# A change to a kernel

A Trainium2 kernel in raw Bass. Each change is traced through the code before it is run; then its result is given, and at the end why.

## The inputs

The reference program's inputs, by name, type and shape:

~~~text
L0_attn_x: float32 [2, 1024, 256]
L0_attn_W_key: float32 [64, 256]
L0_attn_W_value: float32 [64, 256]
L0_attn_W_output: float32 [256, 64]
L0_attn_W_shift: float32 [256, 256]
L0_attn_gate: float32 [256]
L0_attn_time_decay: float32 [64]
L0_attn_time_first: float32 [64]
L0_attn_ln_gamma: float32 [256]
L0_attn_ln_beta: float32 [256]
L0_ffn_W0: float32 [1024, 256]
L0_ffn_bias0: float32 [1024]
L0_ffn_W1: float32 [256, 1024]
L0_ffn_bias1: float32 [256]
L1_attn_Wq: float32 [256, 256]
L1_attn_bq: float32 [256]
L1_attn_Wk: float32 [256, 256]
L1_attn_bk: float32 [256]
L1_attn_Wv: float32 [256, 256]
L1_attn_bv: float32 [256]
L1_attn_Wo: float32 [256, 256]
L1_attn_bo: float32 [256]
L1_ffn_gate_w: float32 [8, 256]
L1_ffn_expert_fc1: float32 [8, 176, 256]
L1_ffn_expert_fc2: float32 [8, 176, 256]
L1_ffn_expert_proj: float32 [8, 256, 176]
L1_ffn_shared_fc1: float32 [704, 256]
L1_ffn_shared_fc2: float32 [704, 256]
L1_ffn_shared_proj: float32 [256, 704]
L1_ffn_shared_gate_w: float32 [1, 256]
~~~

## The kernel

This version passes the check below. Parts that the changes do not touch are left out, as marked.

~~~python
from contextlib import ExitStack
import math
import numpy as np
import concourse.bass as bass
from concourse import mybir
F32, F16 = mybir.dt.float32, mybir.dt.float16
ALU, ACT, AX = mybir.AluOpType, mybir.ActivationFunctionType, mybir.AxisListType
P = 128
B, T, D = 2, 1024, 256
KD = D // P
GT = 4
GW = GT * P
NG = B * T // GW
FF = 1024
FC = FF // P
NST = 64
NE, FE, FS = 8, 176, 704
FM = NE * FE + FS
MC = -(-FM // P)
ML = FM - (MC - 1) * P
NR = NE + 1
# ... lines 22 to 32 stand in the diff
WS = 2.0 ** 8
US = 2.0 ** 4
CS = 2.0 ** 8
SEL = US / (WS * CS)
# ... lines 37 to 45 left out
O_PR = O_F2 + KD * FM
O_AQ = O_PR + MC * D
O_AK = O_AQ + KD * D
O_AV = O_AK + KD * D
O_AO = O_AV + KD * D
# ... lines 51 to 57 stand in the diff
S_B0, S_LW, S_U, S_BQ, S_BK = 0, FC, FC + 1, FC + 2, FC + 4
SCOLS = FC + 6
R_B1, R_G, R_GAM, R_BET, R_BV, R_BO = range(6)
def block_kernel(nc, x_in, w_in, small_in, rows_in, ident_in, sel_in, order_in, masks_in, alibi_in, out):
    ctx = ExitStack()
    with ctx:
        def sb(name, shape, dt):
            return ctx.enter_context(nc.sbuf_tensor(name, shape, dt))
        def sem(name):
            return ctx.enter_context(nc.semaphore(name))
        shared = sb("shared", [P, SHARED // 4], F32)
        def part_of_shared():
            at = [0]
            def part(name, shape, dt):
# ... lines 72 to 74 left out
                assert at[0] <= SHARED, (name, at[0])
# ... lines 76 to 82 left out
        wkv_part, moe_part, att_part = part_of_shared(), part_of_shared(), part_of_shared()
# ... lines 84 to 91 left out
        ve = sb("ve", [P, GT], F32)
        rstd = sb("rstd", [P, GT], F32)
# ... lines 94 to 98 left out
        small = sb("small", [P, SCOLS], F32)
        rows = sb("rows", [P, 6, D], F32)
        ident = sb("ident", [P, P], F16)
# ... lines 102 to 104 left out
        hT = sb("hT", [P, FC, GW], F16)
# ... lines 106 to 129 left out
        zh = wkv_part("zh", [P, GT, D], F16)
        zl = wkv_part("zl", [P, GT, D], F16)
        zTh = wkv_part("zTh", [P, KD, GW], F16)
        zTl = wkv_part("zTl", [P, KD, GW], F16)
        ka = wkv_part("ka", [NST, GW], F32)
        ev = wkv_part("ev", [NST, GW], F32)
        zve = sb("zve", [P, GT], F32)
        zrstd = sb("zrstd", [P, GT], F32)
        kb = wkv_part("kb", [NST, GW], F32)
        wkv = wkv_part("wkv", [NST, GW], F32)
        decay = sb("decay", [NST, 1], F32)
        decayw = wkv_part("decayw", [NST, GW], F32)
        nu = sb("nu", [NST, 1], F32)
# ... lines 143 to 163 stand in the diff
        low_banks = [ctx.enter_context(nc.psum_tensor(f"bank{i}", [P, 512], F32)) for i in range(2)]
        mid = ctx.enter_context(nc.psum_tensor("mid", [P, 4, 512], F32))
        bank = [low_banks[0][:], low_banks[1][:]] + [mid[:, i, :] for i in range(4)]
        ybank = ctx.enter_context(nc.psum_tensor("ybank", [P, 2, 512], F32))
        tp = bank[0].bitcast(F16).rearrange("p (k c) -> p k c", k=KD)
        order4 = order[:].unsqueeze(1).to_broadcast([P, GT, NE])
        tp2 = bank[1].bitcast(F16).rearrange("p (k c) -> p k c", k=KD)
# ... lines 171 to 177 left out
        x_done = sem("x_done")
# ... lines 179 to 181 left out
        ve_done = sem("ve_done")
        rstd_done = sem("rstd_done")
# ... lines 184 to 238 left out
        p32_done = sem("p32_done")
        ph_done = sem("ph_done")
        pl_done = sem("pl_done")
# ... lines 242 to 251 stand in the diff
        mt_ready = sem("mt_ready")
        mT_done = sem("mT_done")
        st_ready = sem("st_ready")
        exp_done = sem("exp_done")
        pv_done = sem("pv_done")
# ... lines 257 to 259 left out
        att_done = sem("att_done")
        ah_done = sem("ah_done")
        al_done = sem("al_done")
        ath_ready = sem("ath_ready")
        atl_ready = sem("atl_ready")
# ... lines 265 to 273 stand in the diff
        def tiles(g, t=0, n=GT):
            return bass.ds(g * GT + t, n)
        def W(parts, col, n, rows_=P):
            return parts[0:rows_, col:col + n]
        def row(i, n):
            return rows[:, i:i + 1, :].to_broadcast([P, n, D])
        def pe_transpose_high(pe, n):
            pe.wait_ge(nh_done, n + 1)
            for t in range(GT):
                for k in range(KD):
                    last = nc.tensor.transpose(tp[:, k, t * P:(t + 1) * P], nh[:, t, k * P:(k + 1) * P], ident[:])
            last.then_inc(th_ready, 1)
        def pe_transpose_low(pe, n, ns):
            pe.wait_ge(nl_done, ns + 1)
            pe.wait_ge(xTh_done, n + 1)
            for t in range(GT):
                for k in range(KD):
                    last = nc.tensor.transpose(tp[:, k, t * P:(t + 1) * P], nl[:, t, k * P:(k + 1) * P], ident[:])
# ... lines 292 to 306 left out
        def pe_ffn(pe, n, f, g, steps):
# ... lines 308 to 315 left out
            def project(c):
                pe.wait_ge(gelu_done, FC * f + c + 1)
                if c == 0:
                    pe.wait_ge(x_done, n + 1)
# ... lines 320 to 336 left out
        def pe_moe(pe, n, ns, m, g, steps):
# ... lines 338 to 351 left out
            def project(c):
                rows_ = P if c < MC - 1 else ML
                pe.wait_ge(ul_done, MC * m + c + 1)
                if c == 0:
                    pe.wait_ge(x_done, n + 1)
# ... lines 357 to 375 left out
        def pe_wkv(pe, n, ns, q, b):
            pe.wait_ge(xTh_done, n + 2)
            pe.wait_ge(xTl_done, ns + 2)
            for j in range(2):
                if j == 0:
                    pe.wait_ge(x_done, n + 1)
# ... lines 382 to 410 left out
            for j in range(2):
                pe.wait_ge(stl_done, q + j + 1)
                if j == 1:
                    pe.wait_ge(x_done, n + 2)
# ... lines 415 to 420 left out
        def act_round(act, n):
# ... lines 422 to 424 left out
            nc.scalar.copy(nh[:], n32[:]).then_inc(nh_done, 1)
        def act_high_out(act, n, g):
            act.wait_ge(th_ready, n + 1)
            nc.scalar.copy(xTh[:, :, tokens(g)], tp).then_inc(xTh_done, 1)
# ... lines 429 to 431 left out
        def act_routes_out(act, m):
            act.wait_ge(ct_ready, m + 1)
            nc.scalar.copy(cT[:], tp[0:2 * NR, 0, :]).then_inc(cT_done, 1)
        def act_weights(act, r):
            for j in range(RING):
                act.wait_ge(w_in_done[j], 16 * (r + 1))
                nc.scalar.activation(wh[:, bass.ds((RING * r + j) * WCH, WCH)], stage[:, j, :], ACT.Copy,
                                     scale=WS).then_inc(w_high, 1)
        def act_ffn(act, f, steps):
            for c in range(FC):
                act.wait_ge(h_ready, FC * f + c + 1)
                nc.scalar.activation(hT[:, c, :], bank[2 + c % 4], ACT.Gelu, bias=small[:, S_B0 + c:S_B0 + c + 1],
                                     scale=1 / WS).then_inc(gelu_done, 1)
                for step in steps.get(c, ()):
                    step(act)
        def act_moe(act, m, steps):
            for c in range(MC):
                rows_ = P if c < MC - 1 else ML
                act.wait_ge(h1_ready, MC * m + c + 1)
                nc.scalar.activation(sg[0:rows_, c % 2, :], bank[2 + c % 2][0:rows_, :], ACT.Silu,
                                     scale=1 / WS).then_inc(silu_done, 1)
                act.wait_ge(u32_done, MC * m + c + 1)
                nc.scalar.copy(uh[0:rows_, c % 2, :], u32[0:rows_, c % 2, :]).then_inc(uh_done, 1)
                for step in steps.get(c, ()):
                    step(act)
        def act_wkv(act, q):
            for j in range(2):
# ... lines 459 to 461 left out
                nc.scalar.copy(zh[:], zn[:]).then_inc(zh_done, 1)
# ... lines 463 to 465 left out
                nc.scalar.copy(zTh[:], tp2).then_inc(zTh_done, 1)
            for j in range(2):
                act.wait_ge(kv_ready, q + j + 1)
                nc.scalar.activation(ka[:], bank[2 + j][0:NST, :], ACT.Exp, scale=-1 / WS).then_inc(ek_done, 1)
# ... lines 470 to 472 left out
                nc.scalar.copy(sth[:, j, :], st32[:, j, :]).then_inc(sth_done, 1)
# ... lines 474 to 476 left out
        def dve_moments(dve, n, g, first=False):
            dve.wait_ge(x_done, 1 if first else n - 2)
# ... lines 479 to 482 left out
            dve.sem_inc(wait_carrier, 1)
# ... lines 484 to 487 left out
            nc.vector.tensor_scalar(ve[:], mv[:, :, 1], EPS, None, ALU.add).then_inc(ve_done, 1)
        def dve_scale(dve, n, g):
            dve.wait_ge(rstd_done, n + 1)
# ... lines 491 to 504 left out
        def dve_skip(dve, n, j):
            dve.wait_ge(n32_done, n + 1)
            nc.vector.tensor_tensor(R[:, j, :, :], n32[:], omg[:].unsqueeze(1).to_broadcast([P, GT, D]),
                                    ALU.mult).then_inc(R_done, 1)
        def dve_routes(dve, m):
# ... lines 510 to 539 left out
            nc.vector.tensor_tensor(s1[:], s1[:], s2[:], ALU.add).then_inc(rt_sel, 1)
            nc.vector.tensor_scalar(comb[:, :, NE:NR], er[:, :, NE:NR], 1.0, None, ALU.add).then_inc(rt_sel, 1)
# ... lines 542 to 545 left out
            nc.vector.tensor_scalar(comb[:, :, NE:NR], er[:, :, NE:NR], CS, None, ALU.mult).then_inc(comb_done, 1)
# ... lines 547 to 558 left out
        def dve_ffn_sum(dve, n, f, g):
            dve.wait_ge(y_ready, n + 1)
            for h in range(2):
                nc.vector.scalar_tensor_tensor(t16[:, h, :].rearrange("p (t d) -> p t d", t=2),
                                               ybank[:, h, :].rearrange("p (t d) -> p t d", t=2), 1 / WS,
                                               row(R_B1, 2), ALU.mult, ALU.add).then_inc(t16_done, 1)
# ... lines 565 to 569 left out
            last.then_inc(x_done, 1)
        def dve_sum(dve, n, g, factor):
# ... lines 572 to 576 left out
            last.then_inc(x_done, 1)
        def dve_moe(dve, m, steps):
            for c in range(MC):
# ... lines 580 to 582 left out
                nc.vector.tensor_tensor(pr[0:rows_, c % 2, :], bank[4 + c % 2][0:rows_, :], sg[0:rows_, c % 2, :],
                                        ALU.mult).then_inc(pr_done, 1)
                dve.wait_ge(pr_done, MC * m + c + 1)
                nc.vector.tensor_tensor(u32[0:rows_, c % 2, :], bank[1][0:rows_, :], pr[0:rows_, c % 2, :],
                                        ALU.mult).then_inc(u32_done, 1)
                for step in steps.get(c, ()):
                    step(dve)
        def dve_wkv(dve, n, q, b):
            for j in range(2):
# ... lines 592 to 598 left out
                nc.vector.tensor_tensor(z[:], z[:], R[:, j, :, :], ALU.add).then_inc(wk_step, 1)
# ... lines 600 to 604 left out
                dve.sem_inc(wait_carrier, 1)
# ... lines 606 to 609 left out
                nc.vector.tensor_scalar(zve[:], mv[:, :, 1], EPS, None, ALU.add).then_inc(zve_done, 1)
# ... lines 611 to 630 left out
            for j in range(2):
                dve.wait_ge(ek_done, q + j + 1)
                nc.vector.tensor_scalar(kb[:], ka[:], 1.0, None, ALU.add).then_inc(wk2_step, 1)
# ... lines 634 to 636 left out
                nc.vector.scalar_tensor_tensor(wkv[:], bank[4 + j][0:NST, :], 1 / WS, ev[:], ALU.mult,
                                               ALU.mult).then_inc(wk2_step, 1)
                dve.wait_ge(wk2_step, 2 * (q + j) + 2)
                nc.vector.tensor_tensor_scan(st32[:, j, :], decayw[:], wkv[:],
                                             0.0 if j == 0 else st32[:, 0, GW - 1:GW], ALU.mult,
                                             ALU.add).then_inc(st_done, 1)
                dve.wait_ge(sth_done, q + j + 1)
                nc.vector.tensor_tensor(stl[:, j, :], st32[:, j, :], sth[:, j, :], ALU.subtract).then_inc(stl_done, 1)
            for j in range(2):
                dve_sum(dve, n + j, 2 * b + j, 1 / WS)
        def pool_root(pool, n, src, dst, src_done, dst_done):
            pool.wait_ge(src_done, n + 1)
            nc.gpsimd.tensor_tensor(dst[:], src[:], mhalf[:], ALU.pow).then_inc(dst_done, 1)
        def pool_moe(pool, m, steps):
            for c in range(MC):
                rows_ = P if c < MC - 1 else ML
                pool.wait_ge(uh_done, MC * m + c + 1)
                nc.gpsimd.tensor_tensor(ul[0:rows_, c % 2, :], u32[0:rows_, c % 2, :], uh[0:rows_, c % 2, :],
                                        ALU.subtract).then_inc(ul_done, 1)
                for step in steps.get(c, ()):
# ... lines 657 to 667 stand in the diff
        def pe_qkv(pe, n, ns, a, g):
            pe.wait_ge(xTh_done, n + 1)
            pe.wait_ge(xTl_done, ns + 1)
            for i, off in enumerate((O_AQ, O_AK)):
                for m in range(KD):
# ... lines 673 to 675 left out
                    for k in range(KD):
                        for j, (ws, xs) in enumerate(((wh, xTh), (wh, xTl), (wl, xTh))):
                            last = nc.tensor.matmul(bank[2 + o % 2], W(ws, off + k * D + m * P, P),
# ... lines 679 to 682 left out
            pe.wait_ge(v_done, a + 1)
            for t in range(GT):
                for j, (xs, ws) in enumerate(((xTh, wh), (xTh, wl), (xTl, wh))):
                    for k in range(KD):
                        last = nc.tensor.matmul(ybank[:, t // 2, (t % 2) * D:(t % 2 + 1) * D], xs[:, k, tokens(g, t, P)],
# ... lines 688 to 690 left out
        def act_qkv(act, a):
            for o in range(4):
                act.wait_ge(qk_ready, 4 * a + o + 1)
                act.wait_ge(pl_done, 4 * a + o + 1)
                q = o < 2
                m = o % 2
                nc.scalar.activation(p32[:, o % 2, :], bank[2 + o % 2], ACT.Identity,
# ... lines 698 to 779 stand in the diff
                                        skip_group_check=True)
            last.then_inc(st_ready, 1)
        def act_exp(act, u, s):
            c0 = span(s)
            act.wait_ge(pv_done, NS * u + s + 1)
            for j in range(QH):
                e = QH * s + j
                act.wait_ge(st_ready, QH * NS * u + e + 1)
                nc.scalar.activation(prob_t[:, s % 2, j, c0:512], bank[e % 2][:, c0:512], ACT.Exp,
                                     scale=1 / SS).then_inc(exp_done, 1)
        def pe_values(pe, u, par, s):
            qc, kt = STEPS[s]
            c0 = span(s)
# ... lines 793 to 799 stand in the diff
        def act_out(act, u, i):
            act.wait_ge(pv_done, NS * u + (HALF, NS)[i] + 2)
            nc.scalar.copy(o32, ybank[:, 0, :]).then_inc(o32_done, 1)
        def pe_out(pe, u, i):
            pe.wait_ge(o32_done, 2 * u + i + 1)
            for t in range(GT):
                last = nc.tensor.transpose(ybank[:, 1, t * P:(t + 1) * P], o32[:, t * P:(t + 1) * P], ident32[:])
            last.then_inc(ot_ready, 1)
        def dve_out(dve, u, i):
            dve.wait_ge(ot_ready, 2 * u + i + 1)
            ot = ybank[:, 1, :].rearrange("p (t j c) -> p t j c", t=GT, j=QH)
            nc.vector.reciprocal(rec[:], ot[:, :, :, DH]).then_inc(rec_done, 1)
            dve.wait_ge(rec_done, 2 * u + i + 1)
            dst = att[:, bass.ds(u * TT + (QC - 1 - i) * GT, GT), :].rearrange("p t (j c) -> p t j c", j=QH)
# ... lines 814 to 855 stand in the diff
            for t in range(GT):
                for k in range(KD):
                    last = nc.tensor.transpose(tp[:, k, t * P:(t + 1) * P], nh[:, t, k * P:(k + 1) * P], ident[:])
# ... lines 859 to 861 left out
            for t in range(GT):
                for k in range(KD):
                    last = nc.tensor.transpose(tp[:, k, t * P:(t + 1) * P], nl[:, t, k * P:(k + 1) * P], ident[:])
            last.then_inc(atl_ready, 1)
            pe.wait_ge(aTl_done, a + 1)
            pe.wait_ge(x_done, n + 1)
            for t in range(GT):
                for j, (xs, ws) in enumerate(((xTh, wh), (xTh, wl), (xTl, wh))):
                    for k in range(KD):
                        last = nc.tensor.matmul(ybank[:, t // 2, (t % 2) * D:(t % 2 + 1) * D], xs[:, k, tokens(g, t, P)],
# ... lines 872 to 874 left out
        def att_rows(b, j):
            return att[:, bass.ds(b * (H // QH) * TT, H // QH * TT), :].rearrange(
                "p (q t) c -> p t q c", t=TT)[:, j * GT:(j + 1) * GT, :, :]
        def quads(v):
# ... lines 879 to 885 stand in the diff
            act.wait_ge(ath_ready, a + 1)
            nc.scalar.copy(xTh[:, :, tokens(2 * b + j)], tp).then_inc(aTh_done, 1)
        def dve_att_project(dve, n, a, b, j):
# ... lines 889 to 893 left out
            for h in range(2):
                last = nc.vector.scalar_tensor_tensor(n32[:, 2 * h:2 * h + 2, :],
                                                      ybank[:, h, :].rearrange("p (t d) -> p t d", t=2), 1 / WS,
                                                      row(R_BO, 2), ALU.mult, ALU.add)
# ... lines 898 to 900 left out
            nc.vector.tensor_tensor(xs, xs, n32[:], ALU.add).then_inc(x_done, 1)
# ... lines 902 to 917 left out
        def pool_next(n):
            return {0: lambda e: pool_root(e, n, ve, rstd, ve_done, rstd_done)}
# ... lines 920 to 922 left out
        def _(sp):
            sp.dma_start(small[:], small_in).then_inc(const_done, 16)
            sp.dma_start(rows[:], rows_in).then_inc(const_done, 16)
            sp.dma_start(ident[:], ident_in).then_inc(const_done, 16)
# ... lines 927 to 930 left out
            sp.dma_start(masks[:], masks_in).then_inc(const_done, 16)
            with sp.Fori(1, NWG) as r:
                for j in range(RING):
# ... lines 934 to 958 stand in the diff
                             x[:, g * GT:(g + 1) * GT, :]).then_inc(out_done, 16)
            sp.wait_ge(out_done, 16 * NG)
        @block.gpsimd
        def _(pool):
            nc.gpsimd.memset(mhalf[:], -0.5).then_inc(pool_set, 1)
            pool.wait_ge(pool_set, 1)
            with pool.Fori(0, 5) as n:
                pool_root(pool, n, ve, rstd, ve_done, rstd_done)
            with pool.Fori(0, B) as b:
                pool_root(pool, 5 + 2 * b, ve, rstd, ve_done, rstd_done)
                for j in range(2):
                    pool_root(pool, 2 * b + j, zve, zrstd, zve_done, zrstd_done)
                pool_root(pool, 6 + 2 * b, ve, rstd, ve_done, rstd_done)
            with pool.Fori(9, 13) as n:
                pool_root(pool, n, ve, rstd, ve_done, rstd_done)
# ... lines 974 to 981 stand in the diff
        @block.tensor
        def _(pe):
            pe.wait_ge(const_done, 6 * 16)
            pe.sem_inc(pv_done, 2)
            pe_transpose_high(pe, 0)
            pe.wait_ge(w_low, 3)
            with pe.Fori(0, NG - 1) as g:
                pe_ffn(pe, g, g, g, {4: [lambda e: pe_transpose_high(e, g + 1)]})
            pe_ffn(pe, 3, 3, 3, {4: [lambda e: pe_transpose_high(e, 4)], 6: [lambda e: pe_transpose_low(e, 4, 0)]})
            with pe.Fori(0, B) as b:
# ... lines 992 to 1002 left out
            def pe_moe_layer(n0, m0, last):
# ... lines 1004 to 1006 left out
                with pe.Fori(0, NG - 1) as g:
# ... lines 1008 to 1012 left out
            pe_moe_layer(12, 0, merged(*[moe_prepare(pe_next(16 + k, SPLIT[16] + k), at)
                                         for k, at in enumerate(LAST_AT)]))
            pe.wait_ge(xTl_done, SPLIT[16] + 3)
            pe_transpose_high(pe, 19)
            pe_transpose_low(pe, 19, SPLIT[16] + 3)
            pe.wait_ge(x_done, 17)
# ... lines 1019 to 1030 stand in the diff
            pe_unit(pe, NQ - 2, 0, NQ // 2 - 1)
            pe_unit(pe, NQ - 1, 1, NQ // 2 - 1, nxt=False)
            with pe.Fori(0, NG) as g:
                pe_att_project(pe, 16 + g, g, g)
# ... lines 1035 to 1038 left out
        def _(act):
            for g in range(NG):
                act.dma_start(x[:, g * GT:(g + 1) * GT, :],
                              x_in[g * GW:(g + 1) * GW, :].rearrange("(t p) d -> p t d", p=P)).then_inc(x_in_done, 16)
            act.sem_inc(exp_done, 2)
            act_weights(act, 0)
            act.wait_ge(const_done, 6 * 16)
            nc.scalar.activation(eg[:], rows[:, R_G, :], ACT.Exp, scale=-1.0).then_inc(act_set, 1)
            nc.scalar.activation(decay[:], small[0:NST, S_LW:S_LW + 1], ACT.Exp).then_inc(act_set, 1)
            nc.scalar.activation(nu[:], small[0:NST, S_U:S_U + 1], ACT.Exp).then_inc(act_set, 1)
            nc.scalar.activation(bq4[:], small[:, S_BQ:S_BQ + KD], ACT.Copy, scale=SS / math.sqrt(DH)).then_inc(act_set, 1)
            nc.scalar.copy(ident32[:], ident[:]).then_inc(act_set, 1)
# ... lines 1051 to 1066 left out
            with act.Fori(0, NG - 1) as g:
# ... lines 1068 to 1071 left out
            def act_moe_layer(n0, m0, last):
                act_exp_routes(act, m0)
                act_routes_out(act, m0)
                with act.Fori(0, NG - 1) as g:
# ... lines 1076 to 1078 left out
                         MC - 1: [lambda e: act_routes_out(e, m0 + g + 1)]}))
                act_moe(act, m0 + NG - 1, last)
            act_moe_layer(12, 0, merged(*[moe_prepare(act_next(16 + k, k), at) for k, at in enumerate(LAST_AT)]))
            act_round(act, 19)
# ... lines 1083 to 1089 stand in the diff
            act_unit(act, NQ - 2, 0)
            act_unit(act, NQ - 1, 1, nxt=False)
            with act.Fori(0, B) as b:
                for j in range(2):
# ... lines 1094 to 1098 left out
        def _(dve):
            nc.vector.memset(decayw[:], 1.0).then_inc(set_done, 1)
            dve.wait_ge(x_in_done, 16 * NG)
            dve.sem_inc(x_done, 1)
            dve.sem_inc(mx_done, 2)
# ... lines 1104 to 1109 stand in the diff
            nc.vector.tensor_scalar(gsc[:], eg[:], 1.0, None, ALU.add).then_inc(set_done, 1)
            dve.wait_ge(set_done, 2)
            nc.vector.tensor_scalar(decayw[:], decayw[:], decay[:], None, ALU.mult).then_inc(set_done, 1)
            nc.vector.tensor_scalar(nu[:], nu[:], -1.0, None, ALU.mult).then_inc(set_done, 1)
            nc.vector.reciprocal(gsc[:], gsc[:]).then_inc(set_done, 1)
            dve.wait_ge(set_done, 5)
            nc.vector.tensor_scalar(omg[:], gsc[:], -1.0, 1.0, ALU.mult, ALU.add).then_inc(set_done, 1)
            dve.wait_ge(set_done, 6)
            nc.vector.tensor_scalar(gsc[:], gsc[:], 1 / WS, None, ALU.mult).then_inc(set_done, 1)
            dve.wait_ge(set_done, 7)
            dve_weights(dve, 1)
            with dve.Fori(0, NG - 1) as g:
# ... lines 1122 to 1139 left out
            with dve.Fori(0, NG - 1) as g:
# ... lines 1141 to 1146 left out
            def dve_moe_layer(n0, m0, last):
                s0 = SPLIT[n0]
                dve_routes(dve, m0)
                with dve.Fori(0, NG - 1) as g:
                    dve_moe(dve, m0 + g, merged(
                        moe_prepare(dve_next(n0 + g + 1, s0 + g + 1, g + 1), 1),
                        {8: [lambda e: dve_routes(e, m0 + g + 1)]}))
                    dve_sum(dve, n0 + g, g, 0.5 / (WS * US))
                dve_moe(dve, m0 + NG - 1, last)
# ... lines 1156 to 1170 stand in the diff
            dve_unit(dve, NQ - 2)
            dve_unit(dve, NQ - 1, nxt=False)
            with dve.Fori(0, B) as b:
                for j in range(2):
                    dve_att_project(dve, 16 + 2 * b + j, 2 * b + j, b, j)
            dve_normalise(dve, 20, 0)
            dve_low(dve, 20, SPLIT[20])
            dve_low_out(dve, SPLIT[20], 0)
            dve_moe_layer(20, NG, {})
# ... lines 1180 to 1185 stand in the diff
    proj[0:NE * FE] = i["L1_ffn_expert_proj"].transpose(0, 2, 1).reshape(NE * FE, D)
    proj[NE * FE:FM] = i["L1_ffn_shared_proj"].T
    w = np.zeros((P, WCOLS), np.float32)
    for at, part in ((O_W0, cols(i["L0_ffn_W0"].T, KD)), (O_W1, cols(i["L0_ffn_W1"].T, FC)),
                     (O_SH, cols(i["L0_attn_W_shift"].T, KD)), (O_WK, cols(i["L0_attn_W_key"].T, KD)),
# ... lines 1191 to 1197 stand in the diff
    small = np.zeros((P, SCOLS), np.float32)
# ... lines 1199 to 1206 stand in the diff
    ident = np.eye(P, dtype=np.float16)
    sel = np.zeros((2 * NR, MC * P), np.float16)
    for j in range(FM):
        e = min(j // FE, NE)
        sel[e, j] = sel[NR + e, j] = SEL
    order = np.broadcast_to(np.arange(NE, 0, -1, dtype=np.float32), (P, NE))
    upper = np.triu(np.full((P, P), MASK, np.float16), 1)
    masks = np.stack([upper, upper.T], 1)
    slopes = np.array([2.0 ** (-0.5 * (h + 1)) for h in range(H)], np.float32)
    scaled = np.tile(slopes, B).astype(np.float64) * SS
# ... lines 1217 to 1228 stand in the diff
    import concourse.bacc as bacc
    from concourse.bass_utils import run_bass_kernel_spmd
    nc = bacc.Bacc("TRN2", target_bir_lowering=False, num_devices=1)
    arrays = {f"in_{k}": np.ascontiguousarray(v) for k, v in packed(inputs).items()}
    args = [nc.dram_tensor(k, a.shape, mybir.dt.from_np(a.dtype), kind="ExternalInput").ap() for k, a in arrays.items()]
    out = nc.dram_tensor("out_x", (B * T, D), F32, kind="ExternalOutput").ap()
    block_kernel(nc, *args, out)
    r = run_bass_kernel_spmd(nc, [arrays], core_ids=[0])
    return r.results[0]["out_x"].reshape(B, T, D)
~~~

## The check

Each version is built for the chip and then run in the instruction-level simulator with its race detector on. The run must end, and the outputs must be finite and agree with the reference within bounds. A version can fail by a data race, a semaphore race, a deadlock, NaN or inf, wrong values, a read of memory that it has not written, or a refusal by the build. The simulator fills memory that was never written with NaN and refuses most reads of bytes that still belong to an earlier tile.

## Change 1, to the kernel above

~~~diff
--- before.py
+++ after.py
@@ -22,11 +22,13 @@
 H = 16
 DH = D // H
 TT = T // P
+HH = H // 2
 QH = 4
 NQ = B * H // QH
 VW = DH + 1
 KR = 4 + 3 * DH
 QC = T // 512
+MU = QH * TT
 SS = 16.0
 MASK = -60000.0
 EPS = 1e-5
@@ -51,7 +53,7 @@
 WCOLS = O_AO + KD * D
 WCH = 1000
 RING = 4
-SHARED = 48 * 1024
+SHARED = 49 * 1024
 NCHUNK = WCOLS // WCH
 NWG = NCHUNK // RING
 assert WCOLS % WCH == 0 and NCHUNK % RING == 0
@@ -143,21 +145,21 @@
         st32 = wkv_part("st32", [NST, 2, GW], F32)
         sth = wkv_part("sth", [NST, 2, GW], F16)
         stl = wkv_part("stl", [NST, 2, GW], F16)
-        qop = att_part("qop", [P, 2, QH, T], F16)
-        kop = att_part("kop", [P, 2, QH, T], F16)
+        qop = att_part("qop", [P, QC, QH * 512], F16).rearrange("p q (j c) -> p q j c", j=QH)
+        kop = att_part("kop", [P, QC, QH * 512], F16).rearrange("p q (j c) -> p q j c", j=QH)
+        vals = att_part("vals", [P, B * 2 * TT * HH * VW], F32)
+        vals_by = vals.rearrange("p (m t h c) -> p m t h c", m=B * 2, t=TT, h=HH)
         prob_t = att_part("prob_t", [P, 2, QH * 512], F32).rearrange("p a (j c) -> p a j c", j=QH)
         rest = prob_t.rearrange("p a j c -> p (a j c)")
         p32 = rest[:, 0:2 * GW].rearrange("p (a c) -> p a c", a=2)
         psplit = rest[:, 2 * GW:4 * GW].bitcast(F16).rearrange("p (a h c) -> p a h c", a=2, h=2)
-        vst = hT[:].rearrange("p a b -> p (a b)").bitcast(F32)[:, 0:GT * H * VW].rearrange(
-            "p (t h c) -> p t h c", t=GT, h=H)
-        vq = hT[:].rearrange("p a b -> p (a b)").bitcast(F32)[:, 0:2 * TT * QH * VW].rearrange(
-            "p (a r) -> p a r", a=2)
         att = stage_raw[:].rearrange("p (t d) -> p t d", d=QH * DH)
         o32 = t16[:].rearrange("p a b -> p (a b)").bitcast(F32)
-        mxs = sb("mxs", [P, QH * TT], F32)
-        mneg = sb("mneg", [P, QH * TT], F16)
-        mT = sb("mT", [QH * TT, 2, P], F16)
+        mxs = sb("mxs", [P, MU], F32)
+        mneg = sb("mneg", [P, QC, MU // QC], F16)
+        vq = hT[:, 1:1 + 2 * TT * QH * VW * 2 // GW + 1, :].rearrange("p a b -> p (a b)").bitcast(F32)[
+            :, 0:2 * TT * QH * VW].rearrange("p (a t r) -> p a t r", a=2, t=TT)
+        mT = hT[0:MU // QC, 0, :].rearrange("p (a h c) -> p a h c", a=2, h=QC)
         masks = sb("masks", [P, 2, P], F16)
         rec = sb("rec", [P, GT, QH], F32)
         bq4 = sb("bq4", [P, KD], F32)
@@ -242,10 +244,13 @@
         v_ready = sem("v_ready")
         v_done = sem("v_done")
         scratch_done = [sem(f"scratch_done{i}") for i in range(2)]
-        vscratch_done = sem("vscratch_done")
-        ones_in = sem("ones_in")
+        pos_done = sem("pos_done")
+        ones_done = sem("ones_done")
+        vones_done = sem("vones_done")
+        vq_done = sem("vq_done")
         op_in = [sem(f"op_in{i}") for i in range(2)]
-        m_in = [sem(f"m_in{i}") for i in range(2)]
+        ql_in = [sem(f"ql_in{i}") for i in range(2)]
+        m_in = [[sem(f"m_in{i}{h}") for h in range(QC)] for i in range(2)]
         s_ready = sem("s_ready")
         mx_done = sem("mx_done")
         mneg_done = sem("mneg_done")
@@ -265,9 +270,7 @@
         aTh_done = sem("aTh_done")
         aTl_done = sem("aTl_done")
         ob_done = sem("ob_done")
-        qs_dram = nc.dram_tensor("scratch_q", [2, B * D, T], F16).ap()
-        ks_dram = nc.dram_tensor("scratch_k", [2, B * D, T], F16).ap()
-        vs_dram = nc.dram_tensor("scratch_v", [NQ, T, QH * VW], F32).ap()
+        op_dram = nc.dram_tensor("scratch_operands", [2, B * 2, KR * HH, T], F16).ap()
         RT_STEPS = 16
         def tokens(g, t=0, n=GW):
             return bass.ds(g * GW + t * P, n)
@@ -657,11 +660,12 @@
                     step(pool)
         STEPS = [(qc, kt) for qc in reversed(range(QC)) for kt in range(4 * (qc + 1))]
         NS = len(STEPS)
-        MU = QH * TT
-        SLOTS = QH * (NS - 3)
-        M_AT = [round(MU * min(1.0, e / SLOTS)) for e in range(QH * NS + 1)]
+        HEAVY = MU // QC
+        M_SLOTS = {}
+        for v in range(MU):
+            slot = 2 + 28 * v // HEAVY if v < HEAVY else 31 + 17 * (v - HEAVY) // HEAVY
+            M_SLOTS.setdefault(slot, []).append(v)
         HALF = 4 * QC
-        IN_DMAS = 9
         def span(s):
             qc, kt = STEPS[s]
             return max(0, kt * P - qc * 512)
@@ -698,82 +702,91 @@
                                      bias=bq4[:, m:m + 1] if q else small[:, S_BK + m:S_BK + m + 1],
                                      scale=SS / math.sqrt(DH) / WS if q else 1 / WS).then_inc(p32_done, 1)
                 act.wait_ge(p32_done, 4 * a + o + 1)
-                act.wait_ge(scratch_done[o % 2], 32 * (2 * a + o // 2 + 1))
+                act.wait_ge(scratch_done[o % 2], 48 * (2 * a + o // 2 + 1))
                 nc.scalar.copy(psplit[:, o % 2, 0, :], p32[:, o % 2, :]).then_inc(ph_done, 1)
-        def dve_qkv(dve, a):
+        def dve_qkv(dve, a, b, j):
             for o in range(4):
                 dve.wait_ge(ph_done, 4 * a + o + 1)
                 nc.vector.tensor_tensor(psplit[:, o % 2, 1, :], p32[:, o % 2, :], psplit[:, o % 2, 0, :],
                                         ALU.subtract).then_inc(pl_done, 1)
             dve.wait_ge(v_ready, a + 1)
-            dve.wait_ge(vscratch_done, 64 * (a + 1))
             for t in range(GT):
                 last = nc.vector.scalar_tensor_tensor(
-                    vst[:, t, :, 0:DH], ybank[:, t // 2, (t % 2) * D:(t % 2 + 1) * D].rearrange("p (h c) -> p h c", h=H),
-                    1 / WS, rows[:, R_BV, :].rearrange("p (h c) -> p h c", h=H), ALU.mult, ALU.add)
+                    vals_by[:, bass.ds(2 * b, 2), j * GT + t, :, 0:DH],
+                    ybank[:, t // 2, (t % 2) * D:(t % 2 + 1) * D].rearrange("p (m h c) -> p m h c", m=2, h=HH), 1 / WS,
+                    rows[:, R_BV, :].rearrange("p (m h c) -> p m h c", m=2, h=HH), ALU.mult, ALU.add)
             last.then_inc(v_done, 1)
+        PLACES = (((0, 2), (1,)), ((0, 1), (2,)))
         def sp_qkv(sp, a, b, j):
             for o in range(4):
-                dst = qs_dram if o < 2 else ks_dram
                 for part, done in ((0, ph_done), (1, pl_done)):
                     sp.wait_ge(done, 4 * a + o + 1 + 2 * part)
-                    sp.dma_start(dst[part, bass.ds(b * D + (o % 2) * P, P), j * GW:(j + 1) * GW],
-                                 psplit[:, o % 2, part, :]).then_inc(scratch_done[o % 2], 16)
-            sp.wait_ge(v_done, a + 2)
-            for quad in range(H // QH):
-                dst = vs_dram[bass.ds(b * (H // QH) + quad, 1), j * GW:(j + 1) * GW, :]
-                sp.dma_start(dst.rearrange("u (t p) c -> p (u t) c", p=P),
-                             vst[:, :, quad * QH:(quad + 1) * QH, :].rearrange("p t h c -> p t (h c)")
-                             ).then_inc(vscratch_done, 16)
-        def sp_operands(sp, u, par):
-            for c, (op, src, parts) in enumerate(((qop, qs_dram, (0, 1, 0)), (kop, ks_dram, (0, 0, 1)))):
-                sp.dma_start(op[0:4, par, :, :], alibi_in[c, 0:4, bass.ds(u * QH, QH), :]).then_inc(op_in[par], 16)
-                for i, part in enumerate(parts):
-                    sp.dma_start(op[4 + i * DH:4 + (i + 1) * DH, par, :, :],
-                                 src[part, bass.ds(u * QH * DH, QH * DH), :].rearrange("(j d) n -> d j n", d=DH)
-                                 ).then_inc(op_in[par], 16)
-            sp.dma_start(vq[:, par, :].rearrange("p (t c) -> p t c", t=TT),
-                         vs_dram[bass.ds(u, 1), :, :].rearrange("u (t p) c -> p (u t) c", p=P)).then_inc(op_in[par], 16)
+                    for place in PLACES[o // 2][part]:
+                        row0 = (4 + place * DH) * HH
+                        dst = op_dram[o // 2, bass.ds(2 * b + o % 2, 1), row0:row0 + P, j * GW:(j + 1) * GW]
+                        sp.dma_start(dst.rearrange("m r n -> r (m n)"),
+                                     psplit[:, o % 2, part, :]).then_inc(scratch_done[o % 2], 16)
+        def sp_load(sp, i, par, c, q, done):
+            op = (qop, kop)[c]
+            src = op_dram[c, bass.ds(i, 1), :, q * 512:(q + 1) * 512].rearrange("m (r h) n -> r (m h) n", h=HH)
+            sp.dma_start(op[64 * par:64 * par + KR, q, :, :], src[:, par * QH:(par + 1) * QH, :]).then_inc(done, 16)
+        def sp_load_upper(sp, i, par):
+            sp_load(sp, i, par, 1, 1, op_in[par])
+            sp_load(sp, i, par, 0, 1, op_in[par])
+        def sp_load_lower(sp, i, par):
+            sp_load(sp, i, par, 1, 0, op_in[par])
+            sp_load(sp, i, par, 0, 0, ql_in[par])
+        def block_of(v):
+            return v % HEAVY // GT, GT * (QC - 1 - v // HEAVY) + v % GT
         def pe_max_block(pe, u, par, v):
-            j, qt = v // TT, v % TT
+            j, qt = block_of(v)
+            r0 = 64 * par
             pe.wait_ge(mx_done, MU * u + v + 1)
             dst = mid[:, 2 * (v % 2):2 * (v % 2) + 2, :]
             n = (qt + 1) * P
-            for k0 in range(0, n, 512):
-                w = min(512, n - k0)
-                nc.tensor.matmul(dst[:, k0 // 512, 0:w], qop[0:KR, par, j, qt * P:(qt + 1) * P],
-                                 kop[0:KR, par, j, k0:k0 + w], start=True, stop=False, skip_group_check=True)
+            for q in range(-(-n // 512)):
+                w = min(512, n - q * 512)
+                nc.tensor.matmul(dst[:, q, 0:w], qop[r0:r0 + KR, qt // GT, j, (qt % GT) * P:(qt % GT + 1) * P],
+                                 kop[r0:r0 + KR, q, j, 0:w], start=True, stop=False, skip_group_check=True)
             nc.tensor.matmul(dst[:, qt // 4, (qt % 4) * P:(qt % 4 + 1) * P], ident[:], masks[:, 0, :],
                              start=False, stop=True, skip_group_check=True).then_inc(s_ready, 1)
         def dve_max_block(dve, u, v):
-            qt = v % TT
+            qt = block_of(v)[1]
             dve.wait_ge(s_ready, MU * u + v + 1)
             flat = mid[:, 2 * (v % 2):2 * (v % 2) + 2, :].rearrange("p a b -> p (a b)")
             nc.vector.tensor_reduce(mxs[:, v:v + 1], flat[:, 0:(qt + 1) * P], AX.X, ALU.max).then_inc(mx_done, 1)
-        def dve_max_end(dve, u):
-            dve.wait_ge(mx_done, MU * (u + 1) + 2)
+        def dve_max_end(dve, u, h):
+            dve.wait_ge(mx_done, MU * u + (h + 1) * HEAVY + 2)
             if not isinstance(u, int) or u:
-                dve.wait_ge(mt_ready, u)
-            nc.vector.tensor_scalar(mneg[:], mxs[:], -1.0, None, ALU.mult).then_inc(mneg_done, 1)
-        def pe_max_end(pe, u):
-            pe.wait_ge(mneg_done, u + 1)
-            if not isinstance(u, int) or u:
-                pe.wait_ge(att_done, 2 * u - 1)
-            nc.tensor.transpose(ybank[0:MU, 1, 0:P // 2].bitcast(F16), mneg[:], ident[:]).then_inc(mt_ready, 1)
-        def act_max_end(act, u, par):
-            act.wait_ge(mt_ready, u + 1)
-            nc.scalar.copy(mT[:, par, :], ybank[0:MU, 1, 0:P // 2].bitcast(F16)).then_inc(mT_done, 1)
-        def sp_max_row(sp, u, par):
-            sp.wait_ge(mT_done, u + 1)
-            sp.dma_start(qop[KR:KR + 1, par, :, :].rearrange("p j n -> p (j n)"), mT[:, par, :]).then_inc(m_in[par], 16)
+                dve.wait_ge(mt_ready, 2 * u - 1 + h)
+            nc.vector.tensor_scalar(mneg[:, h, :], mxs[:, h * HEAVY:(h + 1) * HEAVY], -1.0, None,
+                                    ALU.mult).then_inc(mneg_done, 1)
+        def pe_max_end(pe, u, h):
+            pe.wait_ge(mneg_done, 2 * u + h + 1)
+            if h:
+                pe.wait_ge(att_done, 2 * u + 1)
+                pe.wait_ge(mT_done, 2 * u + 1)
+            elif not isinstance(u, int) or u:
+                pe.wait_ge(mT_done, 2 * u)
+            nc.tensor.transpose(ybank[0:HEAVY, 1, 0:P // 2].bitcast(F16), mneg[:, h, :], ident[:]).then_inc(mt_ready, 1)
+        def act_max_end(act, u, par, h):
+            act.wait_ge(mt_ready, 2 * u + h + 1)
+            nc.scalar.copy(mT[:, par, h, :], ybank[0:HEAVY, 1, 0:P // 2].bitcast(F16)).then_inc(mT_done, 1)
+        def sp_max_row(sp, u, par, h):
+            sp.wait_ge(mT_done, 2 * u + h + 1)
+            row0 = 64 * par + KR
+            sp.dma_start(qop[row0:row0 + 1, QC - 1 - h, :, :].rearrange("p j c -> p (j c)"),
+                         mT[:, par, h, :]).then_inc(m_in[par][h], 16)
         def pe_scores(pe, u, par, s, j):
             qc, kt = STEPS[s]
             c0 = span(s)
             e = QH * s + j
             pe.wait_ge(exp_done, QH * NS * u + e + 1)
             diag = kt >= 4 * qc
-            last = nc.tensor.matmul(bank[e % 2][:, c0:512], kop[0:KR + 1, par, j, kt * P:(kt + 1) * P],
-                                    qop[0:KR + 1, par, j, qc * 512 + c0:(qc + 1) * 512], start=True, stop=not diag,
+            r0 = 64 * par
+            last = nc.tensor.matmul(bank[e % 2][:, c0:512],
+                                    kop[r0:r0 + KR + 1, kt // GT, j, (kt % GT) * P:(kt % GT + 1) * P],
+                                    qop[r0:r0 + KR + 1, qc, j, c0:512], start=True, stop=not diag,
                                     skip_group_check=True)
             if diag:
                 last = nc.tensor.matmul(bank[e % 2][:, c0:c0 + P], ident[:], masks[:, 1, :], start=False, stop=True,
@@ -793,7 +806,7 @@
             pe.wait_ge(exp_done, QH * NS * u + QH * (s + 1) + 2)
             for j in range(QH):
                 last = nc.tensor.matmul(ybank[32 * j:32 * j + VW, 0, c0:512],
-                                        vq[:, par, (kt * QH + j) * VW:(kt * QH + j + 1) * VW],
+                                        vq[:, par, kt, j * VW:(j + 1) * VW],
                                         prob_t[:, s % 2, j, c0:512], start=(kt == 0), stop=(kt == 4 * qc + 3),
                                         skip_group_check=True)
             last.then_inc(pv_done, 1)
@@ -814,42 +827,53 @@
             nc.vector.tensor_tensor(dst, ot[:, :, :, 0:DH], rec[:].unsqueeze(3).to_broadcast([P, GT, QH, DH]),
                                     ALU.mult).then_inc(att_done, 1)
         def pe_unit(pe, u, par, i, nxt=True):
-            pe.wait_ge(m_in[par], 16 * (i + 1))
+            pe.wait_ge(vq_done, u + 1)
+            pe.wait_ge(m_in[par][0], 16 * (i + 1))
             for s in range(NS):
+                if s == HALF:
+                    pe.wait_ge(m_in[par][1], 16 * (i + 1))
                 for j in range(QH):
                     pe_scores(pe, u, par, s, j)
-                    if nxt:
-                        if s == 0 and j == 0:
-                            pe.wait_ge(op_in[1 - par], 16 * IN_DMAS * (i + par + 1))
-                        for v in range(M_AT[QH * s + j], M_AT[QH * s + j + 1]):
-                            pe_max_block(pe, u + 1, 1 - par, v)
+                    for v in M_SLOTS.get(QH * s + j, ()) if nxt else ():
+                        if v == 0:
+                            pe.wait_ge(op_in[1 - par], 48 * (i + par + 1))
+                        if v == HEAVY:
+                            pe.wait_ge(ql_in[1 - par], 16 * (i + par + 1))
+                        pe_max_block(pe, u + 1, 1 - par, v)
+                if s == 1:
+                    pe_max_end(pe, u, 1)
+                if s == HALF and nxt:
+                    pe_max_end(pe, u + 1, 0)
                 if s == HALF + 1:
-                    if not nxt:
-                        pe.wait_ge(att_done, 2 * u)
+                    pe.wait_ge(mT_done, 2 * u + (3 if nxt else 2))
                     pe_out(pe, u, 0)
                 if s >= 1:
                     pe_values(pe, u, par, s - 1)
-                if s == HALF + 2 and nxt:
-                    pe_max_end(pe, u + 1)
             pe_values(pe, u, par, NS - 1)
-            if nxt:
-                pe.wait_ge(mT_done, u + 2)
-            pe.wait_ge(att_done, 2 * u + 1)
+            pe.wait_ge(att_done, 2 * u + 2)
             pe_out(pe, u, 1)
         def act_unit(act, u, par, nxt=True):
             for s in range(NS):
                 act_exp(act, u, s)
+                if s == 1:
+                    act_max_end(act, u, par, 1)
                 if s == HALF:
+                    if nxt:
+                        act_max_end(act, u + 1, 1 - par, 0)
                     act_out(act, u, 0)
-                if s == HALF + 2 and nxt:
-                    act_max_end(act, u + 1, 1 - par)
             act_out(act, u, 1)
         def dve_unit(dve, u, nxt=True):
             if nxt:
-                for v in range(MU):
+                for v in range(HEAVY):
                     dve_max_block(dve, u + 1, v)
-                dve_max_end(dve, u + 1)
+                dve_max_end(dve, u + 1, 0)
+                for v in range(HEAVY, HEAVY + 6):
+                    dve_max_block(dve, u + 1, v)
             dve_out(dve, u, 0)
+            if nxt:
+                for v in range(HEAVY + 6, MU):
+                    dve_max_block(dve, u + 1, v)
+                dve_max_end(dve, u + 1, 1)
             dve_out(dve, u, 1)
         def pe_att_project(pe, n, a, g):
             pe.wait_ge(ah_done, a + 1)
@@ -879,7 +903,7 @@
             return v[:].rearrange("p t (q c) -> p t q c", c=QH * DH)
         def act_att_project(act, a, b, j):
             act.wait_ge(al_done, a + 1)
-            act.wait_ge(att_done, 2 * NQ)
+            act.wait_ge(att_done, 2 * NQ + 1)
             for t in range(GT):
                 last = nc.scalar.copy(quads(nh)[:, t], att_rows(b, j)[:, t])
             last.then_inc(ah_done, 1)
@@ -934,25 +958,32 @@
                     sp.wait_ge(w_low, RING * r + j - (RING - 1))
                     sp.dma_start(stage[:, j, :], w_in[:, bass.ds((RING * r + j) * WCH, WCH)]).then_inc(w_in_done[j], 16)
             sp.wait_ge(x_done, 17)
-            for par in range(2):
-                sp.dma_start(kop[KR:KR + 1, par, :, :], alibi_in[1, 4:5, 0:QH, :]).then_inc(ones_in, 16)
-                sp.sem_inc(scratch_done[par], 32)
-            sp.sem_inc(vscratch_done, 64)
+            for c in range(2):
+                sp.dma_start(op_dram[c, :, 0:4 * HH, :], alibi_in[c]).then_inc(pos_done, 16)
+                sp.sem_inc(scratch_done[c], 48)
             with sp.Fori(0, B) as b:
                 for j in range(2):
                     sp_qkv(sp, 2 * b + j, b, j)
+            sp.wait_ge(pos_done, 32)
             for par in range(2):
-                sp.wait_ge(scratch_done[par], 32 * (2 * NG + 1))
-            sp.wait_ge(vscratch_done, 64 * (NG + 1))
-            sp_operands(sp, 0, 0)
-            sp_operands(sp, 1, 1)
-            sp_max_row(sp, 0, 0)
+                sp.wait_ge(scratch_done[par], 48 * (2 * NG + 1))
+            sp.wait_ge(ones_done, 1)
+            for par in range(2):
+                sp_load_upper(sp, 0, par)
+                sp_load_lower(sp, 0, par)
+            sp_max_row(sp, 0, 0, 0)
+            sp_max_row(sp, 0, 0, 1)
             with sp.Fori(0, NQ // 2 - 1) as i:
                 for par in range(2):
-                    sp_max_row(sp, 2 * i + par + 1, 1 - par)
-                    sp.wait_ge(pv_done, NS * (2 * i + par + 1) + 2)
-                    sp_operands(sp, 2 * i + par + 2, par)
-            sp_max_row(sp, NQ - 1, 1)
+                    u = 2 * i + par
+                    sp.wait_ge(st_ready, QH * (NS * u + HALF))
+                    sp_load_upper(sp, i + 1, par)
+                    sp_max_row(sp, u + 1, 1 - par, 0)
+                    sp.wait_ge(st_ready, QH * NS * (u + 1))
+                    sp_load_lower(sp, i + 1, par)
+                    sp_max_row(sp, u + 1, 1 - par, 1)
+            sp_max_row(sp, NQ - 1, 1, 0)
+            sp_max_row(sp, NQ - 1, 1, 1)
             for g in range(NG):
                 sp.wait_ge(x_done, 22 + g)
                 sp.dma_start(out[g * GW:(g + 1) * GW, :].rearrange("(t p) d -> p t d", p=P),
@@ -974,8 +1005,24 @@
             with pool.Fori(0, NG - 1) as g:
                 pool_moe(pool, g, moe_prepare(pool_next(13 + g), 1))
             pool_moe(pool, NG - 1, merged(*[moe_prepare(pool_next(16 + k), at) for k, at in enumerate(LAST_AT)]))
-            for n in (19, 20):
-                pool_root(pool, n, ve, rstd, ve_done, rstd_done)
+            pool.wait_ge(x_done, 17)
+            for par in range(2):
+                last = nc.gpsimd.memset(kop[64 * par + 32:64 * par + 64, :, :, :].rearrange("p q j c -> p (q j c)"), 1.0)
+            last.then_inc(ones_done, 1)
+            pool_root(pool, 19, ve, rstd, ve_done, rstd_done)
+            def pool_values(i, par):
+                nc.gpsimd.tensor_copy(vq[:, par, :, :],
+                                      vals_by[:, bass.ds(i, 1), :, par * QH:(par + 1) * QH, :].rearrange(
+                                          "p m t h c -> p (m t) (h c)")).then_inc(vq_done, 1)
+            pool.wait_ge(v_done, NG + 1)
+            pool.wait_ge(vones_done, 1)
+            for par in range(2):
+                pool_values(0, par)
+            with pool.Fori(0, NQ // 2 - 1) as i:
+                for par in range(2):
+                    pool.wait_ge(pv_done, NS * (2 * i + par + 1) + 2)
+                    pool_values(i + 1, par)
+            pool_root(pool, 20, ve, rstd, ve_done, rstd_done)
             with pool.Fori(0, NG - 1) as g:
                 pool_moe(pool, NG + g, moe_prepare(pool_next(21 + g), 1))
             pool_moe(pool, 2 * NG - 1, {})
@@ -1019,12 +1066,13 @@
             with pe.Fori(0, NG) as g:
                 pe_qkv(pe, 16 + g, SPLIT[16] + g, g, g)
             pe.wait_ge(v_done, NG + 1)
-            pe.wait_ge(op_in[0], 16 * IN_DMAS)
+            pe.wait_ge(op_in[0], 48)
+            pe.wait_ge(ql_in[0], 16)
             for v in range(MU):
                 pe_max_block(pe, 0, 0, v)
-            pe_max_end(pe, 0)
-            pe.wait_ge(mT_done, 1)
-            pe.wait_ge(ones_in, 32)
+            pe_max_end(pe, 0, 0)
+            pe.wait_ge(ones_done, 1)
+            pe.wait_ge(vones_done, 1)
             with pe.Fori(0, NQ // 2 - 1) as i:
                 pe_unit(pe, 2 * i, 0, i)
                 pe_unit(pe, 2 * i + 1, 1, i)
@@ -1083,7 +1131,7 @@
             act_high_out(act, 19, 3)
             with act.Fori(0, NG) as a:
                 act_qkv(act, a)
-            act_max_end(act, 0, 0)
+            act_max_end(act, 0, 0, 0)
             with act.Fori(0, NQ // 2 - 1) as i:
                 act_unit(act, 2 * i, 0)
                 act_unit(act, 2 * i + 1, 1)
@@ -1104,6 +1152,7 @@
             dve.sem_inc(pl_done, 2)
             dve.sem_inc(v_done, 1)
             dve.sem_inc(al_done, 1)
+            dve.sem_inc(att_done, 1)
             dve_normalise(dve, 0, 0, first=True)
             dve_weights(dve, 0)
             dve.wait_ge(act_set, 5)
@@ -1156,15 +1205,17 @@
                 dve_sum(dve, n0 + NG - 1, NG - 1, 0.5 / (WS * US))
             dve_moe_layer(12, 0, merged(*[moe_prepare(dve_next(16 + k, SPLIT[16] + k, k), at)
                                           for k, at in enumerate(LAST_AT)]))
-            nc.vector.memset(vst[:, :, :, DH:VW], 1.0)
             dve_normalise(dve, 19, 3)
             dve_low(dve, 19, SPLIT[16] + 3)
             dve_low_out(dve, SPLIT[16] + 3, 3)
-            with dve.Fori(0, NG) as a:
-                dve_qkv(dve, a)
-            for v in range(MU):
-                dve_max_block(dve, 0, v)
-            dve_max_end(dve, 0)
+            nc.vector.memset(vals.rearrange("p (r c) -> p r c", c=VW)[:, :, DH:VW], 1.0).then_inc(vones_done, 1)
+            with dve.Fori(0, B) as b:
+                for j in range(2):
+                    dve_qkv(dve, 2 * b + j, b, j)
+            for h in range(2):
+                for v in range(h * HEAVY, (h + 1) * HEAVY):
+                    dve_max_block(dve, 0, v)
+                dve_max_end(dve, 0, h)
             with dve.Fori(0, NQ // 2 - 1) as i:
                 dve_unit(dve, 2 * i)
                 dve_unit(dve, 2 * i + 1)
@@ -1180,6 +1231,7 @@
 def packed(i):
     def cols(w, chunks):
         return w.reshape(chunks, P, -1).transpose(1, 0, 2).reshape(P, -1)
+    by_dim = np.arange(D).reshape(2, HH, DH).transpose(0, 2, 1).reshape(D)
     fc1 = np.concatenate([i["L1_ffn_expert_fc1"].reshape(NE * FE, D), i["L1_ffn_shared_fc1"]], 0).T
     fc2 = np.concatenate([i["L1_ffn_expert_fc2"].reshape(NE * FE, D), i["L1_ffn_shared_fc2"]], 0).T
     proj = np.zeros((MC * P, D), np.float32)
@@ -1191,7 +1243,8 @@
                      (O_WV, cols(i["L0_attn_W_value"].T, KD)),
                      (O_RT, cols(np.concatenate([i["L1_ffn_gate_w"], i["L1_ffn_shared_gate_w"]], 0).T, KD)),
                      (O_F1, cols(fc1, KD)), (O_F2, cols(fc2, KD)), (O_PR, cols(proj, MC)),
-                     (O_AQ, cols(i["L1_attn_Wq"].T, KD)), (O_AK, cols(i["L1_attn_Wk"].T, KD)),
+                     (O_AQ, cols(i["L1_attn_Wq"][by_dim].T, KD)),
+                     (O_AK, cols(i["L1_attn_Wk"][by_dim].T, KD)),
                      (O_AV, cols(i["L1_attn_Wv"].T, KD)), (O_AO, cols(i["L1_attn_Wo"].T, KD))):
         w[:, at:at + part.shape[1]] = part
     w[0:NST, O_WO:O_WO + D] = i["L0_attn_W_output"].T
@@ -1199,8 +1252,8 @@
     small[:, S_B0:S_B0 + FC] = i["L0_ffn_bias0"].reshape(FC, P).T
     small[0:NST, S_LW] = i["L0_attn_time_decay"]
     small[0:NST, S_U] = i["L0_attn_time_first"]
-    small[:, S_BQ:S_BQ + KD] = i["L1_attn_bq"].reshape(KD, P).T
-    small[:, S_BK:S_BK + KD] = i["L1_attn_bk"].reshape(KD, P).T
+    small[:, S_BQ:S_BQ + KD] = i["L1_attn_bq"][by_dim].reshape(KD, P).T
+    small[:, S_BK:S_BK + KD] = i["L1_attn_bk"][by_dim].reshape(KD, P).T
     rows = np.stack([i["L0_ffn_bias1"], i["L0_attn_gate"], i["L0_attn_ln_gamma"], i["L0_attn_ln_beta"],
                      i["L1_attn_bv"], i["L1_attn_bo"]])
     rows = np.broadcast_to(rows, (P,) + rows.shape)
@@ -1217,12 +1270,12 @@
     high = scaled.astype(np.float16)
     low = ((scaled - high) * T).astype(np.float16)
     pos = np.arange(T)
-    alibi = np.zeros((2, 5, B * H, T), np.float16)
+    alibi = np.zeros((2, 4, B * H, T), np.float16)
     alibi[0, 0], alibi[0, 2] = high[:, None], low[:, None]
     alibi[0, 1], alibi[0, 3] = -pos, -pos / T
     alibi[1, 0], alibi[1, 2] = pos, pos / T
     alibi[1, 1], alibi[1, 3] = high[:, None], low[:, None]
-    alibi[1, 4] = 1.0
+    alibi = alibi.reshape(2, 4, 2 * B, HH, T).transpose(0, 2, 1, 3, 4).reshape(2, 2 * B, 4 * HH, T)
     return {"x": i["L0_attn_x"].reshape(B * T, D), "w": w, "small": small, "rows": rows, "ident": ident, "sel": sel,
             "order": order, "masks": masks, "alibi": alibi}
 def kernel(**inputs):
~~~

### Trace

1. Hunks in order.
- Constants: `HH`=8, `MU`=32, `SHARED` 48 to 49 KiB.
- Buffers: `qop`/`kop` become [P, 2, 4, 512] with parity in partitions 0/64. `vals` is new, `mT` becomes a view of `hT`, and `vq` moves within `hT`.
- Semaphores: `pos_done`, `ones_done`, `vones_done`, `vq_done` and `ql_in` are new, and `m_in` is split per half.
- DRAM: one `op_dram` replaces three scratches.
- `M_SLOTS` replaces `M_AT`.
- `act_qkv` and `sp_qkv` change to 48 per `o`, and `dve_qkv` and the loads change too.
- Max blocks go through `block_of`, and the max end is split in halves `h`.
- `pe_unit`, `act_unit` and `dve_unit` get new placements.
- SP, Pool, PE, ACT and DVE main streams follow. `att_done` gets a preset of 1.
- Host: `by_dim` permutation and `alibi` layout.

2. Space. `qop` is 2·2048·2 = 8192 bytes and `kop` 8192. `vals` is 4·8·8·17·4 = 17408 and `prob_t` 16384. The sum is 50176 = 49·1024, so `assert at[0] <= SHARED` holds with nothing spare. `vq` needs 1088 floats; the slice is 1:6 of `hT`, 2560 halves = 1280 floats. `mT` is 2·2·128 = 512 halves, one row of `hT`. The two views are disjoint. The kernel-wide SBUF total cannot be formed, and growth is at most 1 KiB.

3. Layout. `by_dim` places head h, dim d of group m at m·128 + d·8 + h. `row0 = (4 + place * DH) * HH` then fills rows 32..415 for places 0, 1 and 2, and the alibi DMA fills rows 0..31. `"m (r h) n -> r (m h) n"` gives 52 rows of 8 heads, and the slice `par * QH` picks unit 2i+par. `PLACES` repeats the old order (0,1,0) and (0,0,1). Indices agree.

4. Does the scratch count allow a psplit overwrite in flight? Each o issues three DMAs of 16. At a=0, o=0 the wait is 48, met by `sp.sem_inc(scratch_done[c], 48)`. At a=0, o=2 it is 96, and at a=3, o=3 it is 48·8 = 384, exactly the preset plus seven groups. Only full totals are awaited, as the Trainium skill's DMA page requires. The final waits of 48·9 and `pos_done` 32 precede the first load.

5. Who writes row 52 of `kop`? The Pool memset covers partitions 32..63 and 96..127, which include 52 and 116. SP loads rows 0..51 only after `sp.wait_ge(ones_done, 1)`. The increment sits on the second memset. The GPSIMD page describes each Q7 core popping the broadcast queue in turn, and completion needs all eight, so the second completion covers the first. The `qop` row comes from `sp_max_row`, awaited through `m_in[par][h]`.

6. Operand legality. `qop[r0:r0 + KR]` starts at 0 or 64, legal row starts. Scores write banks 0 and 1 and max blocks write `mid`, so different row tiles use different banks between synchronised uses. The new `scalar_tensor_tensor` output in `dve_qkv` has free dims m, h, c with strides 1088, 17 and 1, which do not merge. The Trainium skill gives three-dimensional patterns for `s3s3d3_tt` but does not say what `scalar_tensor_tensor` takes. This remains an open build question.

7. Preamble of unit 0. `op_in[0]` receives upper k, upper q and lower k = 48, and `ql_in[0]` 16. PE issues 32 blocks while DVE reduces 16, ends half 0, reduces 16 and ends half 1. `pe_max_end(pe, 0, 0)` needs `mneg_done` 1, and ACT then gives `mT_done` 1. At s=1, `pe_max_end(pe, u, 1)` needs `mneg_done` 2, `att_done` 1 (preset) and `mT_done` 1, all present. `vq_done` arrives from Pool after `v_done` 5 and `vones_done` 1. Unit 0 starts.

8. Slots by hand. For v<16 the slot is 2+28v//16, so v=0 is at 2 and v=15 at 28. For v≥16 it is 31 + 17(v−16)//16:
- v=16 at 31, 17 at 32, 18 at 33, 19 at 34, 20 at 35
- v=21 at 36, 22 at 37
- v=23: 119//16=7, slot 38
- v=24: 136//16=8, slot 39
- v=31 at 46

Step s=9 (`HALF + 1`) owns slots 36..39, so v=21 to 24 are all issued before the `pe_out(pe, u, 0)` that follows the j loop.

9. Can PE pass those four, given the DVE order? `dve_unit` runs v=0..15, `dve_max_end(dve, u + 1, 0)`, then `range(HEAVY, HEAVY + 6)` = v 16..21, then `dve_out(dve, u, 0)`. That waits `ot_ready, 2 * u + 1`, which the printed code increments only in `pe_out`.
`mx_done` in unit 0 starts at 2 (preset) + 32 (unit 0 blocks) = 34. After v=0..21 of unit 1 it is 34+22 = 56.
`pe.wait_ge(mx_done, MU * u + v + 1)` for unit 1:
- v=22 needs 55: met.
- v=23 needs 56: met.
- v=24 needs 32+24+1 = 57: not met, as v=22 is unreduced.

10. Does anything else release it? v=22 is reduced only after `dve_out(dve, 0, 0)`, which needs `ot_ready` 1. PE gives that after slot 39 and is held at v=24 inside slot 39. PE runs its stream in order, so `pe_out` cannot pass the wait. A preset of `ot_ready` is not among the printed `sem_inc` lines, and it would let `dve_out` read before the transpose. The cycle is PE(v=24) → DVE(v=22) → `dve_out(0,0)` → PE `pe_out(0,0)`, independent of timing.

11. Are the neighbouring waits of unit 0 reachable first? At s=8, `pe_max_end(pe, 1, 0)` needs `mneg_done` 3 from DVE after v=15, and `mT_done` 2 from ACT at s=1. DVE's own wait there is `mt_ready` 1. ACT's `act_max_end(act, 1, 1, 0)` needs `mt_ready` 3, which that transpose gives. `act_out` needs `pv_done` 10, given by `pe_values` of step 7 at s=8. All close, so slot 39 is reached.

12. Could a race precede it? `sp_load_upper(sp, 1, 0)` waits `st_ready` 32, so the eight upper steps of unit 0 are done, and blocks kt 4..7 and `qop` half 1 are not read again by unit 0. Its max blocks ended earlier. `vq` is rewritten only after `pv_done` 14. `mneg` half 0 is rewritten after `mt_ready` 2u'−1, its last transpose. No unordered pair appears.

13. Weighing. The layout, counters and space agree. The three-dimensional `scalar_tensor_tensor` is a possible build refusal without a rule to decide it. The circular wait at slot 39 of the first unit is certain on every schedule: DVE takes six light blocks before `dve_out`, while PE's placement needs seven reduced before `pe_out`. The forecast is a hang in unit 0.

Verdict before the run: it deadlocks (chance of passing: 3 in 100).

### Result

The version was refused by the build.

~~~text
AssertionError: scalar_tensor_tensor: out lowers to [[12544, 128], [1088, 2], [17, 8], [1, 16]], which has 3 free dimensions of more than one element; the compiler back end takes at most two besides the partition dimension (contiguous dimensions merge: slice or rearrange the operand so that they do, or issue one scalar_tensor_tensor per outer index) (the compiler back end: "ScalarTensorTensor instruction requires 2D or 3D inputs")
  line 1288, in kernel: block_kernel(nc, *args, out)
  line 1146, in block_kernel: @block.vector
  line 1214, in _: dve_qkv(dve, 2 * b + j, b, j)
  line 714, in dve_qkv: last = nc.vector.scalar_tensor_tensor(
~~~

## Trying a fix

The build answers the question that step 6 left open. In `dve_qkv` the output `vals_by[:, bass.ds(2 * b, 2), j * GT + t, :, 0:DH]` lowers to free dimensions 2, 8 and 16 with steps 1088, 17 and 1. The step 1088 is not 8 · 17 and 17 is not 16, so none merge, and this instruction takes two. The change set this off: the old `vst` output had only h and c. A repair can issue one instruction per m, with the increment still on the last. Splitting here keeps the layout that `pool_values` reads. The wait cycle of steps 9 and 10 stands behind the refusal: v=24 needs `mx_done` 57, while `range(HEAVY, HEAVY + 6)` leaves 56. One more block before `dve_out(dve, u, 0)` supplies it.

~~~diff
--- before.py
+++ after.py
@@ -712,8 +712,11 @@
             dve.wait_ge(v_ready, a + 1)
             for t in range(GT):
-                last = nc.vector.scalar_tensor_tensor(
-                    vals_by[:, bass.ds(2 * b, 2), j * GT + t, :, 0:DH],
-                    ybank[:, t // 2, (t % 2) * D:(t % 2 + 1) * D].rearrange("p (m h c) -> p m h c", m=2, h=HH), 1 / WS,
-                    rows[:, R_BV, :].rearrange("p (m h c) -> p m h c", m=2, h=HH), ALU.mult, ALU.add)
+                for m in range(2):
+                    last = nc.vector.scalar_tensor_tensor(
+                        vals_by[:, bass.ds(2 * b + m, 1), j * GT + t, :, 0:DH],
+                        ybank[:, t // 2, (t % 2) * D:(t % 2 + 1) * D].rearrange(
+                            "p (m h c) -> p m h c", m=2, h=HH)[:, m:m + 1, :, :], 1 / WS,
+                        rows[:, R_BV, :].rearrange("p (m h c) -> p m h c", m=2, h=HH)[:, m:m + 1, :, :],
+                        ALU.mult, ALU.add)
             last.then_inc(v_done, 1)
         PLACES = (((0, 2), (1,)), ((0, 1), (2,)))
@@ -868,9 +871,9 @@
                     dve_max_block(dve, u + 1, v)
                 dve_max_end(dve, u + 1, 0)
-                for v in range(HEAVY, HEAVY + 6):
+                for v in range(HEAVY, HEAVY + 7):
                     dve_max_block(dve, u + 1, v)
             dve_out(dve, u, 0)
             if nxt:
-                for v in range(HEAVY + 6, MU):
+                for v in range(HEAVY + 7, MU):
                     dve_max_block(dve, u + 1, v)
                 dve_max_end(dve, u + 1, 1)
~~~

Each output now has free counts 1, 8 and 16, so two remain, and the eight writes of a group cover the same elements. `v_done` still rises once, on the last. With seven light blocks `mx_done` reaches 57, so v=24 issues and `pe_out` follows; v=22 was issued at slot 37, so DVE does not wait on a later block. The remaining risk is a third fault in the new loads, the shared space or another operand's lowering. Chance of passing: 73 in 100.

The patched version failed with a data race.

~~~text
RaceCondition: Serialization hazard (Pool instruction with Q7 core 0 writing SBUF partitions 32-47 then Pool instruction with Q7 core 2 writing SBUF partitions 32-47): the earlier instruction is Pool instruction #102 and engine Pool is only synchronized with Pool instructions through #101 when the current instruction issues; two Q7 cores both reading, or both writing, the same 16 SBUF partitions at the same time can corrupt data and hang the Pool engine (seen on trn2 hardware). Make the Pool engine wait for the earlier instruction's completion before it issues the current one.
Earlier instruction:
I-588 :  PL Memset wait:S[x_done]>=17 out=[dt.float16@shared_set+806912:[[25088, 32], [1, 4096]]] mode=Const constant=15360 
Current instruction:
[cut]
~~~

### A second try, on top of the first

The run shows the first refusal gone; a race that the build stop hid now shows. The earlier instruction is Pool's #102, the memset that waits `x_done` 17: offset 806912 is 32 · 25088 + 4096, so it starts at partition 32 and Q7 core 0 writes 32-47. The current instruction is cut. It is likely the `ALU.pow` of `pool_root(pool, 19, ...)`, the next printed Pool instruction whose operands start at partition 0, where core 2 serves 32-47. It waits only for `ve_done`, and Pool is synchronized only through #101. The change put these memsets at partitions 32 and 96 into the stream. A repair can make Pool wait for both before that root. The memset at 96 shares no partition with the first, so one wait on `ones_done` after both covers them.

~~~diff
--- before.py
+++ after.py
@@ -1013,4 +1013,5 @@
                 last = nc.gpsimd.memset(kop[64 * par + 32:64 * par + 64, :, :, :].rearrange("p q j c -> p (q j c)"), 1.0)
             last.then_inc(ones_done, 1)
+            pool.wait_ge(ones_done, 1)
             pool_root(pool, 19, ve, rstd, ve_done, rstd_done)
             def pool_values(i, par):
~~~

The second memset raises `ones_done` when all its cores have finished, and each core takes the first one before it, so the wait orders both before `pool_root`. Every later Pool instruction printed starts at partition 0 and keeps its cores on the same partitions. The wait depends on nothing but Pool's own stream, so it closes no cycle, and SP and PE keep their counts. What remains is a further race in the attention loop, which this run did not reach. Chance of passing: 76 in 100.

The patched version passed the check.

The run confirms the three edits together: the split by m builds, the seventh light block lets the run end, and the wait on `ones_done` removes the race. No run tested the seventh block alone, and the patched version was not run on a chip. The patch cures the faults and keeps all of the change. It gives up the overlap of Pool's memsets with `pool_root` 19. No further printed place needs the same mend.

## Why change 1 failed

The limit of two free dimensions for `scalar_tensor_tensor` comes from the message. Before the change the output `vst[:, t, :, 0:DH]` had only heads and columns, and the two inputs are contiguous runs of 256 that merge. Only the group index in the output broke the limit.

A second fault stood behind the refusal, and the first patched run showed it. In a Pool compute instruction the Q7 cores are counted from the start partition of the operand. The Trainium skill's page on the GPSIMD engine says that consecutive Pool instructions are no barrier between cores. A Pool instruction that starts at another partition than an earlier one can therefore put two cores on the same 16 partitions, and where both read or both write them, it has to wait for the earlier one's completion. The root after the new memsets waited only for `ve_done`. The message's current instruction is cut, so that it is this root is inferred from the printed order and from core 2 serving partitions 32-47. Before the change no memset stood between the last `pool_moe` and that root.

On a chip. The build refuses this version, so no program exists and nothing reaches a chip.

The trace in hindsight. Step 6 had the right strides, "1088, 17 and 1, which do not merge", but left them as "an open build question", and step 13 ranked that below the hang. Two things were missed: the old output had two free dimensions, so the change raised the count, and a refusal comes before any run.

Step 5 checked the memsets only for completion before SP's loads, and step 12 found "No unordered pair". Neither compared the memsets, which start at partitions 32 and 96, with the Pool instruction that follows them.

The hang of steps 8 to 10 recounts correctly: PE's v=24 falls in slot 39 and needs `mx_done` 57, while DVE stops at 56. No run shows it, since the first patch mended it together with the refusal. The patched version reduces v=16 to 22 before `dve_out` and ends. The error was in calling the hang the first failure.

To carry over. When a destination layout gains an index, lower each operand of every instruction that writes it to step and count pairs, merge what merges, and compare the free-dimension count with that of the passing instruction. Settle this before ranking a deadlock, since a build refusal comes first. When two Pool instructions start at different partitions, adjacent or not, see whether two different Q7 cores both read or both write the same 16 partitions, or one reads what the other wrote, and if so look for a wait on the earlier one's completion.
